# A change to a kernel

A Trainium2 kernel in raw Bass. Each change is traced through the code before it is run; then its result is given, and at the end why.

## The inputs

From the reference program:

~~~python
kernel_name = 'mk_decoder_postln_d1_seqx_r8_7aa371'
~~~

The reference program's inputs, by name, type and shape:

~~~text
x: float32 [2, 256, 256]
ctx_512: float32 [2, 512, 64]
L0_attn_Wq_down: float32 [64, 256]
L0_attn_bq_down: float32 [64]
L0_attn_Wkv_down: float32 [64, 256]
L0_attn_bkv_down: float32 [64]
L0_attn_Wq_up: float32 [128, 64]
L0_attn_bq_up: float32 [128]
L0_attn_Wk_up: float32 [128, 64]
L0_attn_bk_up: float32 [128]
L0_attn_Wv_up: float32 [256, 64]
L0_attn_bv_up: float32 [256]
L0_attn_Wo: float32 [256, 256]
L0_attn_bo: float32 [256]
L0_xattn_Wq: float32 [2048, 256]
L0_xattn_w_kc_q: float32 [16, 128, 192]
L0_xattn_w_kc_kv: float32 [16, 128, 64]
L0_xattn_W_qr: float32 [16, 192, 64]
L0_xattn_W_kr: float32 [16, 64, 64]
L0_xattn_Wo: float32 [256, 2048]
L0_ffn_gate: float32 [8, 256]
L0_ffn_expert_bias: float32 [8]
L0_ffn_w1: float32 [8, 128, 256]
L0_ffn_w2: float32 [8, 256, 128]
L0_ffn_w3: float32 [8, 128, 256]
L0_ffn_shared_w1: float32 [128, 256]
L0_ffn_shared_w2: float32 [256, 128]
L0_ffn_shared_w3: float32 [128, 256]
~~~

## The kernel

This version passes the check below. Parts that the changes do not touch are left out, as marked.

~~~python
from contextlib import ExitStack
import concourse.bass as bass
from concourse import mybir
F32 = mybir.dt.float32
F32R = mybir.dt.float32r
BF16 = mybir.dt.bfloat16
ACT = mybir.ActivationFunctionType
ALU = mybir.AluOpType
AX = mybir.AxisListType
P = 128
D = 256
T = 512
NT = T // P
SEQ = 256
NH = 16
HD = 16
NQUAD = NH // 4
NPAIR = NH // 2
LK = 512
DC = 64
NKC = LK // P
NE = 8
EPS = 1e-5
KROWS = 3 * HD
NUNIT = 2 * NPAIR
NGRP = 2 * NQUAD
# ... lines 27 to 29 left out
def product_slots():
    slots = {}
    for p in range(NPAIR):
        fast = p < 4
        i, j = (p // 2, 2 * (p % 2)) if fast else (p - 2, 1)
        for step, q, at in [("E", p + 2, j), ("M", p, j if fast else j + 1), ("G", p + 1, j + 1 if fast else j + 2)]:
            if q < NPAIR:
                slots.setdefault((i, at), []).append((step, q))
    return slots
# ... lines 39 to 45 stand in the diff
def decoder_layer(nc, xT_in, pk_in, rope_in, spread_in, wE_in, wcT_in, wq_in, bv_up, xn_in, bo, wop_in, wu_in, sh_in,
                  kv_in, w13_in, w2_in, out):
    stack = ExitStack()
    with stack:
        def sb(name, shape, dt=F32, scope=stack):
            return scope.enter_context(nc.sbuf_tensor(name, shape, dt))
        def sem(name):
            return stack.enter_context(nc.semaphore(name))
# ... lines 54 to 56 left out
        pk = sb("pk", [P, PK], scope=cx)
        spread_f = sb("spread_f", [P, 4 * P], scope=cx)
# ... lines 59 to 69 stand in the diff
        xT = x1T
        M_sb = sb("M_sb", [P, 2, NPAIR, P])
        U_sb = sb("U_sb", [P, NPAIR, D])
        kv_dup = sb("kv_dup", [P, 2 * NKC, 2, DC])
        KA = sb("KA", [P, 2 * LK], F32R)
        KB = sb("KB", [DC + 4, 2 * LK], F32R)
# ... lines 76 to 125 left out
        late = ExitStack()
        ctxn = sb("ctxn", [P, NPAIR, T], scope=late)
        x2 = sb("x2", [P, NT, D], scope=late)
        x2T = sb("x2T", [P, 2, T], scope=late)
# ... lines 130 to 139 left out
        before = sb("before", [P, NE, NE], scope=late)
        gexp = sb("gexp", [P, NT, NE], scope=late)
        gsc = sb("gsc", [P, 4, NT, NE], scope=late)
        cmp = sb("cmp", [P, NT, NE, 2, NE], scope=late)
        w13T = sb("w13T", [P, NE, 2, 2, P], BF16, scope=late)
        w2T = sb("w2T", [P, NE, D], BF16, scope=late)
# ... lines 146 to 156 stand in the diff
        ld_pk = sem("ld_pk")
        ld_rope = sem("ld_rope")
# ... lines 159 to 165 left out
        ld_wu = [sem(f"ld_wu{g}") for g in range(4)]
        ld_moe = sem("ld_moe")
# ... lines 168 to 174 stand in the diff
        lat_ps = sem("lat_ps")
        lat_sb = sem("lat_sb")
# ... lines 177 to 196 left out
        exp_sb = sem("exp_sb")
        pv_done = sem("pv_done")
        ct_sb = sem("ct_sb")
        sum_ps = sem("sum_ps")
        sums_sb = sem("sums_sb")
# ... lines 202 to 210 left out
        U_out = sem("U_out")
# ... lines 212 to 217 left out
        r_sb = [sem(f"r_sb{k}") for k in range(3)]
# ... lines 219 to 221 left out
        rstd_sb = [sem(f"rstd_sb{k}") for k in range(3)]
        norm_sb = [sem(f"norm_sb{k}") for k in range(3)]
        nT_ps = [sem(f"nT_ps{k}") for k in range(2)]
        nT_sb = [sem(f"nT_sb{k}") for k in range(2)]
        q_ps = sem("q_ps")
# ... lines 227 to 245 stand in the diff
        gexp_sb = sem("gexp_sb")
        route = [sem(f"route{b}") for b in range(2)]
# ... lines 248 to 252 left out
        xe_dve = sem("xe_dve")
# ... lines 254 to 261 left out
        def _(sp):
# ... lines 263 to 272 left out
            sp.dma_start(bv_row[:], bv_up.rearrange("(a n) -> a n", a=1).broadcast_to([P, D])).then_inc(ld_bv, 16)
# ... lines 274 to 276 left out
            sp.dma_start(x_nat[:], xn_in).then_inc(ld_xn, 16)
            sp.dma_start(bo_row[:], bo.rearrange("(a n) -> a n", a=1).broadcast_to([P, D])).then_inc(ld_bo, 16)
# ... lines 279 to 290 left out
        def _(pool):
            g = nc.gpsimd
            pool.dma_start(kvp[:], kv_in).then_inc(ld_kv, 16)
            g.memset(ident[:], 0.0).then_inc(consts, 1)
# ... lines 295 to 310 stand in the diff
            g.memset(V1[:, :, :, HD:HD + 1], 1.0).then_inc(v_init, 1)
# ... lines 312 to 314 left out
            for kq in range(2):
                pool.wait_ge(half_sb, kq + 1)
                g.tensor_tensor(rtmp[:, kq, 1, :].rearrange("p (b t) -> p b t", b=2), dense[:, kq, 0, :].rearrange("p (b t) -> p b t", b=2),
                                rope[:, 0:1, :].broadcast_to([P, 2, SEQ]), ALU.mult).then_inc(rot_cos, 1)
            for kq in range(2):
                pool.wait_ge(rot_sin, kq + 1)
                pool.wait_ge(rot_cos, kq + 1)
                g.tensor_tensor(dense[:, kq, 1, :], rtmp[:, kq, 0, :], rtmp[:, kq, 1, :], ALU.add).then_inc(rot_sb, 1)
            pool.wait_ge(ld_kv, 16)
            for b in range(2):
                bs = slice(NKC * b, NKC * b + NKC)
                H = DC // 2
                g.tensor_tensor(kv_tmp[:, bs, 0:H], kv_raw[:, bs, H:DC], kvs_sb[:, :, 0:H], ALU.mult).then_inc(kv_rot, 1)
                g.tensor_tensor(kv_tmp[:, bs, H:DC], kv_raw[:, bs, 0:H], kvs_sb[:, :, H:DC], ALU.mult).then_inc(kv_rot, 1)
                g.tensor_tensor(kv_dup[:, bs, 0, :], kv_raw[:, bs, :], kvc_sb[:], ALU.mult).then_inc(kv_rot, 1)
                pool.wait_ge(kv_rot, 5 * b + 3)
                g.tensor_tensor(kv_dup[:, bs, 0, :], kv_dup[:, bs, 0, :], kv_tmp[:, bs, :], ALU.add).then_inc(kv_rot, 1)
# ... lines 332 to 338 stand in the diff
            pool.wait_ge(ld_bo, 16)
            pool.wait_ge(ld_xn, 16)
            for t in range(NT):
                g.tensor_tensor(x_nat[:, t, :], x_nat[:, t, :], bo_row[:], ALU.add).then_inc(xbo, 1)
            def reciprocal_root(k, t):
                pool.wait_ge(mv_sb[k], t + 1)
# ... lines 345 to 361 stand in the diff
                g.affine_select(out=pick_f[:], in_=pick_f[:], pattern=[[-1, NE]], compare_op=ALU.not_equal, fill=1.0,
                                base=-NE * part, channel_multiplier=1).then_inc(pick_set, 1)
# ... lines 364 to 366 left out
            pool.wait_ge(exp_sb, 4 * NGRP)
            pool.dma_start(w13T[:], w13_in).then_inc(ld_moe, 16)
            pool.dma_start(w2T[:], w2_in).then_inc(ld_moe, 16)
            g.memset(before[:], 1.0).then_inc(const2, 1)
# ... lines 371 to 400 stand in the diff
                pool.wait_ge(gates_sb, k // 2 + 1)
                e = 4 * (k // 2) + 2 + k % 2
                g.tensor_tensor(xe[:, 1, e], x2T[:, :, SEQ:2 * SEQ], gates[:, k % 2, :].unsqueeze(1).broadcast_to([P, 2, SEQ]),
                                ALU.mult).then_inc(xe_pool, 1)
            scaled(0)
            scaled(1)
            scaled(2)
            for t in range(2):
                reciprocal_root(2, t)
            scaled(3)
# ... lines 411 to 417 stand in the diff
            if b == 0:
                return xe_dve, e + 1
            k = 2 * (e // 4) + e % 2 + 1
            return (xe_pool, k) if e // 2 % 2 else (xe_dve, NE + k)
# ... lines 422 to 424 left out
        def _(pe):
            def bank(k):
                return ps[:, k, :]
# ... lines 428 to 439 left out
            for swap in range(2):
                for kq in range(2):
                    rows = slice(DC * kq, DC * kq + DC)
                    pe.matmul(bank(4 + 2 * kq + swap), WuT[rows, swap, :], lat[rows, :], start=True, stop=True).then_inc(up_ps, 1)
# ... lines 444 to 495 left out
            def attn_maxT(i):
                if i == 0:
                    pe.wait_ge(consts, 2)
                pe.wait_ge(mpad_sb, i + 1)
                pe.wait_ge(M_out, 2 if i == 0 else min(NPAIR, i + 3))
# ... lines 501 to 504 left out
            def attn_exp(i, pr):
# ... lines 506 to 509 left out
                if n >= 1:
                    pe.wait_ge(exp_sb, 2 * n)
# ... lines 512 to 518 left out
            def attn_pv(i):
                b, g = i // NQUAD, i % NQUAD
                pe.wait_ge(exp_sb, 4 * i + 4)
# ... lines 522 to 524 left out
                if i >= 1:
                    pe.wait_ge(sums_sb, i)
                for kc in range(2):
                    for hh in range(4):
                        mm = pe.matmul(ps[32 * hh:32 * hh + 32, 4, 0:SEQ], V1[:, 2 * b + kc, 4 * g + hh, :],
                                       probs[:, i % 2, hh, kc * SEQ:(kc + 1) * SEQ], start=(kc == 0), stop=(kc == 1),
                                       tile_position=(0, 32 * hh))
                mm.then_inc(pv_done, 1)
# ... lines 533 to 539 stand in the diff
                pe.wait_ge(cn_sb, NQUAD * (t // 2 + 1))
# ... lines 541 to 546 left out
            def normed_T(k, src, t, bank_no):
                pe.wait_ge(norm_sb[k], t + 1)
                for c in range(2):
                    mm = pe.transpose(ps[:, bank_no, c * P:(c + 1) * P], src[:, t, c * P:(c + 1) * P], ident[:])
                mm.then_inc(nT_ps[k], 1)
            def context_T(b):
                if b == 0:
                    pe.wait_ge(kv_rot, 10)
                    pe.wait_ge(consts, 2)
# ... lines 556 to 610 left out
            for i in range(NGRP + 1):
                for j in range(4):
# ... lines 613 to 639 left out
                    if i == 6 and j == 1:
                        pe.wait_ge(E_out, NPAIR)
# ... lines 642 to 645 left out
                    if i == 7 and j == 2:
                        pe.wait_ge(G_out, NPAIR)
# ... lines 648 to 651 left out
                    if i == 8 and j < 2:
                        if j == 0:
                            pe.wait_ge(max_sb, 2 * NGRP)
# ... lines 655 to 657 left out
            def query(n):
                b, p = n // NPAIR, n % NPAIR
                if n == 0:
                    pe.wait_ge(nT_sb[0], 2)
                    pe.wait_ge(U_out, NPAIR // 2)
                    pe.wait_ge(M_out, NPAIR)
                if n == NPAIR:
# ... lines 665 to 742 stand in the diff
                    mm.then_inc(proj_ps[1], 1)
# ... lines 744 to 752 left out
            def gates_T(b, o):
                pe.wait_ge(route[b], 9)
                for u in range(2):
                    mm = pe.transpose(o[0:2 * NE, u * P:(u + 1) * P], ghl[:, 2 * b + u, :].bitcast(F32), ident[:])
                mm.then_inc(rows_ps, 1)
            def spread_gates(b, v):
                pe.wait_ge(rows_sb, b + 1)
# ... lines 760 to 766 stand in the diff
                    pe.wait_ge(nT_sb[1], NT)
                if b == 0 and v >= 2:
                    pe.wait_ge(xe_dve, 2 * v - 2)
                if b == 1 and v == 2:
                    pe.wait_ge(xe_dve, NE + 2)
# ... lines 772 to 777 left out
            def base_rows(b, u):
                pe.matmul(ps[:, 2 + b, u * D:(u + 1) * D], ident[:], x2[:, 2 * b + u, :], start=(u == 0), stop=False,
# ... lines 780 to 791 stand in the diff
                    sem_, count = xe_ready(b, e)
                    pe.wait_ge(sem_, count)
                for w in range(2):
                    for c in range(2):
                        if e < 0:
                            lhsT, rhs = sw13T[:, w, c, :], x2T[:, c, b * SEQ:(b + 1) * SEQ]
                        else:
                            lhsT, rhs = w13T[:, e, w, c, :], xe[:, b, e, c, :]
                        mm = pe.matmul(ps[:, up_bank(q), w * SEQ:(w + 1) * SEQ], lhsT, rhs, start=(c == 0), stop=(c == 1))
                mm.then_inc(up_done, 1)
            def down(q):
# ... lines 803 to 811 left out
                                       stop=(e == NE - 1), skip_group_check=True)
# ... lines 813 to 828 stand in the diff
                        if n == 3 and r == 0:
                            pe.wait_ge(mT_sb, NGRP)
                        if n == 4 and r == 0:
                            pe.wait_ge(r_sb[0], 3)
                        attn_proj(n - 1, ps[:, 7, 0:D], (2 * r, 2 * r + 1))
                    if n == 5 and r in (1, 3):
                        if r == 1:
                            pe.wait_ge(r_sb[0], NT)
                        else:
                            pe.wait_ge(nT_sb[0], 3)
                        normed_T(0, x1, 2 + r // 2, 7)
                    if n == NE + 4:
                        out_proj(0, 2 * r)
                        out_proj(0, 2 * r + 1)
# ... lines 843 to 886 stand in the diff
            up(1)
            up(2)
            base_rows(0, 1)
            up(3)
# ... lines 891 to 918 left out
        def _(act):
# ... lines 920 to 922 left out
            for kq in range(2):
                act.wait_ge(up_ps, kq + 1)
                a.activation(dhi[:, kq, 0, :], ps[:, 4 + 2 * kq, :], ACT.Identity,
                             bias=bias_u[:, 2 * kq:2 * kq + 1]).then_inc(hi_sb, 1)
            def half_out(kq):
                act.wait_ge(lo_sb, kq + 1)
                a.activation(dense[:, kq, 0, :], ps[:, 4 + 2 * kq, :], ACT.Identity,
                             bias=bias_u[:, 2 * kq:2 * kq + 1]).then_inc(half_sb, 1)
# ... lines 931 to 984 left out
            def normed_T(k, dst, t, bank_no):
                act.wait_ge(nT_ps[k], t + 1)
                a.activation(dst[:, :, t * P:(t + 1) * P], ps[:, bank_no, 0:D].rearrange("p (c q) -> p c q", c=2),
                             ACT.Copy).then_inc(nT_sb[k], 1)
# ... lines 989 to 991 left out
            for i in range(NGRP + 1):
                for j in range(4):
# ... lines 994 to 1020 left out
                    if i == 8 and j >= 2:
                        normed_T(0, x1T, j - 2, 8 - j)
            def query_hi(n):
                act.wait_ge(q_ps, n + 1)
                for rows in range(2):
                    for hh in range(2):
# ... lines 1027 to 1039 stand in the diff
                             scale=0.5).then_inc(gexp_sb, 1)
            def gates_T(b, o):
# ... lines 1042 to 1044 left out
                a.activation(gate_rows[0:2 * NE, b, :], o[0:2 * NE, 0:SEQ], ACT.Copy).then_inc(rows_sb, 1)
            def gates_out(v):
# ... lines 1047 to 1049 left out
                a.activation(gates[:].rearrange("p k q -> p (k q)"), ps[:, gates_bank(1, v), :], ACT.Copy).then_inc(gates_sb, 1)
            def silu(q):
                act.wait_ge(up_done, q + 1)
# ... lines 1053 to 1070 stand in the diff
                        attn_sums_out(NGRP - 3 + n)
                    if n < 2 and r == 2:
# ... lines 1073 to 1090 stand in the diff
            normed_T(1, x2T, 3, 1)
            silu(4)
# ... lines 1093 to 1103 left out
        def _(dve):
            v = nc.vector
            v.memset(busy[:], 1.0).then_inc(busy_set, 1)
            v.memset(KB[:].bitcast(F32), 1.0).then_inc(ones_ready, 1)
            dve.wait_ge(ld_pk, 16)
            def half_lo(kq):
                dve.wait_ge(hi_sb, kq + 1)
                v.scalar_tensor_tensor(out=dlo[:, kq, 0, :], in0=ps[:, 4 + 2 * kq, :], scalar=bias_u[:, 2 * kq:2 * kq + 1],
                                       in1=dhi[:, kq, 0, :].bitcast(F32), op0=ALU.add, op1=ALU.subtract).then_inc(lo_sb, 1)
            def sine(kq):
# ... lines 1114 to 1116 left out
                v.scalar_tensor_tensor(out=rtmp[:, kq, 0, :].rearrange("p (b t) -> p b t", b=2),
                                       in0=ps[:, 5 + 2 * kq, :].rearrange("p (b t) -> p b t", b=2),
                                       scalar=bias_u[:, 2 * kq + 1:2 * kq + 2],
                                       in1=rope[:, 1:2, :].broadcast_to([P, 2, SEQ]), op0=ALU.add, op1=ALU.mult).then_inc(rot_sin, 1)
            def rotated_lo(kq):
                dve.wait_ge(hi_sb, 2 + kq + 1)
                v.tensor_tensor(dlo[:, kq, 1, :], dense[:, kq, 1, :], dhi[:, kq, 1, :].bitcast(F32),
                                ALU.subtract).then_inc(lo_sb, 1)
# ... lines 1125 to 1149 left out
            def attn_norm(i):
                b, g = i // NQUAD, i % NQUAD
                dve.wait_ge(sums_sb, i + 1)
                if i >= 1:
                    dve.wait_ge(cn_sb, i)
                v.reciprocal(rcp[:], sums[:]).then_inc(rcp_sb, 1)
                dve.wait_ge(rcp_sb, i + 1)
                c = slice(b * SEQ, (b + 1) * SEQ)
                v.tensor_tensor(CN[:, g, c], CT[:, g, c], rcp[:], ALU.mult).then_inc(cn_sb, 1)
            def norm_stats(k, t, src, base):
                if k < 2:
                    dve.wait_ge(proj_ps[k], t + 1)
                else:
                    dve.wait_ge(down_done, LAST0 + 1 if t < 2 else len(JOBS))
                if base is not None:
                    v.tensor_tensor(resid[:, t, :], src, base[:, t, :], ALU.add).then_inc(r_sb[k], 1)
                    dve.wait_ge(r_sb[k], t + 1)
                    src = resid[:, t, :]
                v.bn_stats(stats[:, t, :], src).then_inc(st_sb[k], 1)
                dve.wait_ge(st_sb[k], t + 1)
                v.bn_aggr(mv[:, k, t, :], stats[:, t, :]).then_inc(mv_sb[k], 1)
            def norm_apply(k, t, dst, src=None):
                dve.wait_ge(rstd_sb[k], t + 1)
                v.tensor_scalar(dst[:, t, :], resid[:, t, :] if src is None else src, mv[:, k, t, 0:1], rstd[:, k, t, 1:2], ALU.subtract,
                                ALU.mult).then_inc(norm_sb[k], 1)
            def attn_max(i, pr):
# ... lines 1176 to 1178 left out
                v.tensor_reduce(mneg[:, i % 2, :, 2 * pr:2 * pr + 2].rearrange("p u h -> p h u"),
                                ps[:, 0:2, :].rearrange("p h (u k) -> p h u k", u=2), AX.X, ALU.max,
                                negate=True).then_inc(max_sb, 1)
# ... lines 1182 to 1192 left out
            def max_rows(i):
# ... lines 1194 to 1196 left out
                v.tensor_tensor(q, ps[:, 7, :].rearrange("p (s q) -> p s q", s=2), q.bitcast(F32), ALU.add).then_inc(mT_sb, 1)
# ... lines 1198 to 1223 left out
            def query_lo(n):
                for hh in range(2):
                    dve.wait_ge(qhi_sb, 4 * n + 4)
                    h = slice(DC * hh, DC * hh + DC)
                    v.tensor_tensor(QB[0:DC, n % NQ, hh, :], ps[h, query_bank(n), 0:SEQ], QA[h, n % NQ, hh, :].bitcast(F32),
# ... lines 1229 to 1258 stand in the diff
                if b == 0:
                    dve.wait_ge(ld_sh, 16)
                    dve.wait_ge(const2, 2)
                v.tensor_scalar(gsc[:, 1, ts], gexp[:, ts], 0.5, 0.5, ALU.mult, ALU.add).then_inc(route[b], 1)
                dve.wait_ge(route[b], 1)
                v.tensor_tensor(gsc[:, 2, ts], gsc[:, 1, ts], ebias.unsqueeze(1).broadcast_to([P, 2, NE]), ALU.add).then_inc(route[b], 1)
                dve.wait_ge(route[b], 2)
                mine = gsc[:, 2, ts, :].unsqueeze(3).broadcast_to([P, 2, NE, NE])
                other = gsc[:, 2, ts, :].unsqueeze(2).broadcast_to([P, 2, NE, NE])
                v.tensor_tensor(cmp[:, ts, :, 1, :], other, mine, ALU.is_equal).then_inc(route[b], 1)
                v.tensor_tensor(cmp[:, ts, :, 0, :], other, mine, ALU.is_gt).then_inc(route[b], 1)
                dve.wait_ge(route[b], 3)
                v.tensor_tensor(cmp[:, ts, :, 1, :], cmp[:, ts, :, 1, :], before[:].unsqueeze(1).broadcast_to([P, 2, NE, NE]),
                                ALU.mult).then_inc(route[b], 1)
                dve.wait_ge(route[b], 5)
                v.tensor_reduce(gsc[:, 0, ts], cmp[:, ts].rearrange("p t e s j -> p t e (s j)"), AX.X, ALU.add).then_inc(route[b], 1)
                dve.wait_ge(route[b], 6)
                v.scalar_tensor_tensor(out=gsc[:, 3, ts], in0=gsc[:, 0, ts], scalar=1.5, in1=gsc[:, 1, ts], op0=ALU.is_lt,
                                       op1=ALU.mult).then_inc(route[b], 1)
                dve.wait_ge(route[b], 7)
                v.tensor_copy(ghl[:, ts, 0:NE], gsc[:, 3, ts]).then_inc(route[b], 1)
                dve.wait_ge(route[b], 8)
                v.tensor_tensor(ghl[:, ts, NE:2 * NE], gsc[:, 3, ts], ghl[:, ts, 0:NE].bitcast(F32), ALU.subtract).then_inc(route[b], 1)
            def scaled(b, e):
                k = e % 2
                dve.wait_ge(gates_ps, 4 * b + e // 2 + 1)
                v.tensor_tensor(xe[:, b, e], x2T[:, :, b * SEQ:(b + 1) * SEQ],
                                ps[:, gates_bank(b, e // 2), k * SEQ:(k + 1) * SEQ].unsqueeze(1).broadcast_to([P, 2, SEQ]),
# ... lines 1287 to 1338 stand in the diff
                dst = hsh[:, b, :] if e < 0 else hid[:, q % 3, :]
                if q >= 3:
                    dve.wait_ge(down_done, q - 2)
                v.tensor_tensor(dst, sil[:, q % 3, :], ps[:, up_bank(q), SEQ:2 * SEQ], ALU.mult).then_inc(hid_sb, 1)
# ... lines 1343 to 1409 left out
        at = slice(DC * kq, DC * kq + DC)
# ... lines 1411 to 1416 left out
    for at in (KROWS, KROWS + 1, 64 + KROWS, 64 + KROWS + 1):
# ... lines 1418 to 1454 left out
~~~

## The check

Each version is built for the chip and then run in the instruction-level simulator with its race detector on. The run must end, and the outputs must be finite and agree with the reference within bounds. A version can fail by a data race, a semaphore race, a deadlock, NaN or inf, wrong values, a read of memory that it has not written, or a refusal by the build. The simulator fills memory that was never written with NaN and refuses most reads of bytes that still belong to an earlier tile. The race detector takes semaphore waits and drains, with what follows from them, as order. Queue order serves between TensorE's matmuls and transposes, except in the row-tile case below; on another engine it does not order a compute instruction's write after an earlier compute instruction's read, whatever the distance. It also counts as data races, when nothing orders them, two engines on one PSUM bank and 32-partition quadrant, reads included; two matmuls from different row tiles of one tiling mode into one bank and quadrant; and two Pool instructions in which different Q7 cores both read or both write the same 16 partitions, the cores being counted from each operand's start partition. A wait on an engine's compute instruction covers its earlier compute instructions. Most reads of SBUF or PSUM bytes last written under another tensor's name are refused, padding included.

## Change 1, to the kernel above

~~~diff
--- before.py
+++ after.py
@@ -39,7 +39,11 @@
 PRODUCTS = product_slots()
 SH = 792
 LAG = 2
-NQ = 2 * LAG + 1
+NQ = 3
+OFF = 7
+def score_bank(u):
+    return u % 2 if u < 4 else (u - 2) % 3
+LAST_IN_BANK = [max([w for w in range(u) if score_bank(w) == score_bank(u)], default=-1) for u in range(4 * NUNIT)]
 JOBS = ([(0, -1)] + [(0, e) for e in range(4)] + [(1, -1)] + [(0, e) for e in range(4, NE)]
         + [(1, e) for e in range(NE)])
 LAST0 = 9
@@ -59,11 +63,10 @@
         busy = sb("busy", [P, 2 * P], BF16, scope=cx)
         cx.close()
         probs = sb("probs", [P, 2, NKC, 512])
+        PT = probs[:].rearrange("p s k q -> p (s k) q")
         ident = sb("ident", [P, P])
-        ones64 = sb("ones64", [P, DC])
         eps_col = sb("eps_col", [P, 1])
         mhalf = sb("mhalf", [P, 1])
-        own_rows = sb("own_rows", [4, 2])
         x_nat = sb("x_nat", [P, NT, D])
         x1 = sb("x1", [P, NT, D])
         x1T = sb("x1T", [P, 2, T])
@@ -146,11 +149,10 @@
         sb("behind_moe", [P, 4416 - 3072], scope=late)
         QA = sb("QA", [P, NQ, 2, SEQ], F32R, scope=late)
         QB = sb("QB", [DC + 4, NQ, 2, SEQ], F32R, scope=late)
-        xmneg = sb("xmneg", [P, 4, 2, 2], scope=late)
-        xmhi = sb("xmhi", [P, 4, 2, 2], F32R, scope=late)
-        xmsplit = sb("xmsplit", [P, 4, 2, 2, 2], scope=late)
-        psums = sb("psums", [P, 2, 512], scope=late)
-        xrcp = sb("xrcp", [P, 2, SEQ], scope=late)
+        xmneg = sb("xmneg", [P, 3, 4], scope=late)
+        xsum = sb("xsum", [P, 3, 4], scope=late)
+        xrcp = sb("xrcp", [P, 3, 4], scope=late)
+        xp = sb("xp", [P, 3, 4, LK], scope=late)
         late.close()
         ps = stack.enter_context(nc.psum_tensor("ps", [P, 8, 512], F32))
         ld_x = sem("ld_x")
@@ -168,7 +170,6 @@
         ld_sh = sem("ld_sh")
         busy_set = sem("busy_set")
         consts = sem("consts")
-        mask_set = sem("mask_set")
         ones_ready = sem("ones_ready")
         spread_sb = sem("spread_sb")
         mpad_zero = sem("mpad_zero")
@@ -227,19 +228,15 @@
         qhi_sb = sem("qhi_sb")
         qlo_sb = sem("qlo_sb")
         qzero = sem("qzero")
-        xmax_ps = sem("xmax_ps")
+        xs_ps = sem("xs_ps")
         xmax_sb = sem("xmax_sb")
-        xmhi_sb = sem("xmhi_sb")
-        xmsplit_sb = sem("xmsplit_sb")
-        xmT_ps = sem("xmT_ps")
-        xm_sb = sem("xm_sb")
-        xexp_ps = sem("xexp_ps")
         xexp_sb = sem("xexp_sb")
-        xadd_sb = sem("xadd_sb")
-        xlast_sb = sem("xlast_sb")
-        xsum_done = sem("xsum_done")
+        xrcp_sb = sem("xrcp_sb")
+        xnorm_sb = sem("xnorm_sb")
+        xT_ps = sem("xT_ps")
+        xT_act = sem("xT_act")
+        xT_dve = sem("xT_dve")
         xpv_done = sem("xpv_done")
-        xrcp_sb = sem("xrcp_sb")
         ctxn_sb = sem("ctxn_sb")
         const2 = sem("const2")
         gate_ps = sem("gate_ps")
@@ -295,16 +292,8 @@
             pool.wait_ge(consts, 1)
             g.affine_select(out=ident[:], in_=ident[:], pattern=[[-1, P]], compare_op=ALU.not_equal, fill=1.0,
                             base=0, channel_multiplier=1).then_inc(consts, 1)
-            g.memset(ones64[:], 1.0).then_inc(consts, 1)
             g.memset(eps_col[:], EPS).then_inc(consts, 1)
             g.memset(mhalf[:], -0.5).then_inc(consts, 1)
-            g.memset(own_rows[:], 1.0).then_inc(mask_set, 1)
-            pool.wait_ge(mask_set, 1)
-            g.affine_select(out=own_rows[:], in_=own_rows[:], pattern=[[-2, 2]], compare_op=ALU.is_ge, fill=0.0,
-                            base=0, channel_multiplier=1).then_inc(mask_set, 1)
-            pool.wait_ge(mask_set, 2)
-            g.affine_select(out=own_rows[:], in_=own_rows[:], pattern=[[2, 2]], compare_op=ALU.is_ge, fill=0.0,
-                            base=1, channel_multiplier=-1).then_inc(mask_set, 1)
             g.memset(mpad[:], 0.0).then_inc(mpad_zero, 1)
             g.memset(V1[:], 0.0).then_inc(v_init, 1)
             pool.wait_ge(v_init, 1)
@@ -332,7 +321,7 @@
                 pool.wait_ge(kv_rot, 5 * b + 4)
                 g.tensor_copy(kv_dup[:, bs, 1, :], kv_dup[:, bs, 0, :]).then_inc(kv_rot, 1)
             g.memset(sel[:], 0.0).then_inc(consts, 1)
-            pool.wait_ge(consts, 6)
+            pool.wait_ge(consts, 5)
             g.affine_select(out=sel[:].rearrange("p (g r) -> p g r", g=4), in_=sel[:].rearrange("p (g r) -> p g r", g=4),
                             pattern=[[-32, 4], [0, 32]], compare_op=ALU.not_equal, fill=1.0,
                             base=-HD, channel_multiplier=1).then_inc(consts, 1)
@@ -345,17 +334,14 @@
                 g.tensor_tensor(rstd[:, k, t, 0:1], mv[:, k, t, 1:2], eps_col[:], ALU.add).then_inc(ve_sb[k], 1)
                 pool.wait_ge(ve_sb[k], t + 1)
                 g.tensor_tensor(rstd[:, k, t, 1:2], rstd[:, k, t, 0:1], mhalf[:], ALU.pow).then_inc(rstd_sb[k], 1)
-            pool.wait_ge(consts, 7)
+            pool.wait_ge(consts, 6)
             for t in range(2):
                 reciprocal_root(0, t)
             pool.wait_ge(M_out, NPAIR)
             pool.wait_ge(U_out, NPAIR // 2)
-            def blank_maxima(n):
-                pool.wait_ge(q_ps, n + 1)
-                g.memset(QB[DC:DC + 4, n % NQ, :, :].bitcast(F32), 0.0).then_inc(qzero, 1)
-                pool.wait_ge(qzero, n + 1)
-            blank_maxima(0)
-            blank_maxima(1)
+            pool.wait_ge(rstd_sb[0], 2)
+            g.memset(QB[DC:DC + 4].bitcast(F32), 0.0).then_inc(qzero, 1)
+            pool.wait_ge(qzero, 1)
             g.memset(pick_f[:], 0.0).then_inc(pick_set, 1)
             for part in range(2):
                 pool.wait_ge(pick_set, part + 1)
@@ -371,30 +357,17 @@
             pool.wait_ge(const2, 1)
             g.affine_select(out=before[:], in_=before[:], pattern=[[1, NE], [-1, NE]], compare_op=ALU.is_gt, fill=0.0,
                             base=0, channel_multiplier=0).then_inc(const2, 1)
-            for n in range(NUNIT + LAG - 1):
-                m = n - LAG
-                if m >= 0:
-                    s = m % 2
-                    pool.wait_ge(xexp_sb, NKC * m + 2)
-                    if m >= 2:
-                        pool.wait_ge(xsum_done, m - 1)
-                    g.tensor_tensor(psums[:, s, :], probs[:, s, 0, :], probs[:, s, 1, :], ALU.add).then_inc(xadd_sb, 1)
-                    for kc in range(2, NKC):
-                        pool.wait_ge(xexp_sb, NKC * m + kc + 1)
-                        pool.wait_ge(xadd_sb, 3 * m + kc - 1)
-                        g.tensor_tensor(psums[:, s, :], psums[:, s, :], probs[:, s, kc, :], ALU.add).then_inc(xadd_sb, 1)
-                if n + 2 < NUNIT:
-                    if m >= 0:
-                        pool.wait_ge(xadd_sb, 3 * m + 3)
-                    else:
-                        pool.wait_ge(const2, 2)
-                    blank_maxima(n + 2)
-                if n in (3, 4):
-                    reciprocal_root(0, n - 1)
-                if n == NPAIR + LAG + 3:
-                    reciprocal_root(1, 0)
-                if n == NPAIR + LAG + 4:
-                    reciprocal_root(1, 1)
+            def xnorm(n, r):
+                pool.wait_ge(xrcp_sb, 2 * n + r // 2 + 1)
+                g.tensor_scalar(xp[:, n % 3, r, :], xp[:, n % 3, r, :], xrcp[:, n % 3, r:r + 1], None, ALU.mult).then_inc(xnorm_sb, 1)
+            pool.wait_ge(const2, 2)
+            for n in range(NUNIT):
+                if n in (4, 5):
+                    reciprocal_root(0, n - 2)
+                if n in (NE + 5, NE + 6):
+                    reciprocal_root(1, n - NE - 5)
+                for r in range(4):
+                    xnorm(n, r)
             reciprocal_root(1, 2)
             reciprocal_root(1, 3)
             def scaled(k):
@@ -411,7 +384,7 @@
             for t in (2, 3):
                 reciprocal_root(2, t)
         def up_bank(q):
-            return 4 + q % 3
+            return (5, 6, 4)[q % 3]
         def gates_bank(b, v):
             return (7, 6)[v % 2] if b == 0 else (7, 1)[v % 2]
         def xe_ready(b, e):
@@ -533,7 +506,7 @@
             def attn_sum(i):
                 b, g = i // NQUAD, i % NQUAD
                 if i == 0:
-                    pe.wait_ge(consts, 7)
+                    pe.wait_ge(consts, 6)
                 pe.wait_ge(ct_sb, i + 1)
                 pe.matmul(ps[:, 4, SEQ:2 * SEQ], sel[:], CT[:, g, b * SEQ:(b + 1) * SEQ], start=True, stop=True).then_inc(sum_ps, 1)
             def attn_proj(t, o, gs):
@@ -665,78 +638,56 @@
                     pe.wait_ge(nT_sb[0], 4)
                 if n >= 2:
                     pe.wait_ge(qlo_sb, 2 * n)
-                if n >= 3:
-                    pe.wait_ge(xm_sb, 2 * (n - 2))
                 for c in range(2):
                     mm = pe.matmul(ps[:, query_bank(n), 0:SEQ], M_sb[:, c, p, :], x1T[:, c, b * SEQ:(b + 1) * SEQ], start=(c == 0), stop=(c == 1))
                 mm.then_inc(q_ps, 1)
-            def xmax(n, r):
+            def xscores(n, r):
                 b = n // NPAIR
                 hh, qt = r // 2, r % 2
                 u = 4 * n + r
                 s = n % NQ
                 if r == 0:
-                    pe.wait_ge(qzero, n + 1)
                     pe.wait_ge(qhi_sb, 4 * n + 4)
                     pe.wait_ge(qlo_sb, 2 * n + 2)
-                if u >= 2:
-                    pe.wait_ge(xmax_sb, u - 1)
+                if u == 0:
+                    pe.wait_ge(qzero, 1)
+                if u == 4:
+                    pe.wait_ge(exp_sb, 4 * NGRP)
+                if LAST_IN_BANK[u] >= 0:
+                    pe.wait_ge(xexp_sb, LAST_IN_BANK[u] + 1)
                 q = slice(qt * P, qt * P + P)
-                o = bank(u % 2)
+                o = bank(score_bank(u))
                 pe.matmul(o, QA[:, s, hh, q], KA[:, b * LK:(b + 1) * LK], start=True, stop=False)
-                pe.matmul(o, QB[:, s, hh, q], KB[:, b * LK:(b + 1) * LK],
-                          start=False, stop=True).then_inc(xmax_ps, 1)
-            def xmaxT(n):
-                pe.wait_ge(xmsplit_sb, n + 1)
-                pe.wait_ge(qlo_sb, 2 * min(NUNIT, n + 3))
-                if n >= 1:
-                    pe.wait_ge(xm_sb, 2 * n)
-                for qt in range(2):
-                    mm = pe.transpose(ps[0:4, 6, qt * P:(qt + 1) * P],
-                                      xmsplit[:, n % 4, qt, :, :].rearrange("p h s -> p (h s)"), ident[:])
-                mm.then_inc(xmT_ps, 1)
-            def xexp(n, kc):
-                b = n // NPAIR
-                u = NKC * n + kc
-                s = n % NQ
+                pe.matmul(o, QB[:, s, hh, q], KB[:, b * LK:(b + 1) * LK], start=False, stop=True).then_inc(xs_ps, 1)
+            def xturn(t):
+                m, kc = t // 4, t % 4
                 if kc == 0:
-                    pe.wait_ge(xm_sb, 2 * n + 2)
-                if u == 0:
-                    pe.wait_ge(exp_sb, 4 * NGRP)
-                if u >= 2:
-                    pe.wait_ge(xexp_sb, u - 1)
-                k0 = b * LK + kc * P
-                o = bank(2 + u % 2)
-                pe.matmul(o, KA[:, k0:k0 + P], QA[:, s, :, :], start=True, stop=False)
-                pe.matmul(o, KB[:, k0:k0 + P], QB[:, s, :, :], start=False, stop=True).then_inc(xexp_ps, 1)
-            def xsum(n):
-                if n == NUNIT - 1:
-                    pe.wait_ge(xlast_sb, NKC - 1)
+                    pe.wait_ge(xnorm_sb, 4 * m + 4)
+                if t >= 2:
+                    pe.wait_ge(xT_dve if t % 2 else xT_act, t // 2)
+                for r in range(4):
+                    mm = pe.transpose(ps[:, 3 + 2 * (t % 2), r * P:(r + 1) * P], xp[:, m % 3, r, kc * P:(kc + 1) * P], ident[:])
+                mm.then_inc(xT_ps, 1)
+            def xpv(m):
+                b = m // NPAIR
+                pe.wait_ge(xT_act, 2 * m + 2)
+                pe.wait_ge(xT_dve, 2 * m + 2)
+                if m == 0:
+                    pe.wait_ge(sums_sb, NGRP)
                 else:
-                    pe.wait_ge(xadd_sb, 3 * n + 3)
-                for hh in range(2):
-                    mm = pe.matmul(ps[DC * hh:DC * hh + DC, 4 + n % 2, SEQ:2 * SEQ], ones64[:],
-                                   psums[:, n % 2, hh * SEQ:(hh + 1) * SEQ], start=True, stop=True)
-                mm.then_inc(xsum_done, 1)
-            def xpv(n, kc):
-                b = n // NPAIR
-                pe.wait_ge(xexp_sb, NKC * n + kc + 1)
-                if kc == 0 and n < 2:
-                    pe.wait_ge(sums_sb, NGRP)
-                if kc == 0 and n >= 2:
-                    pe.wait_ge(ctxn_sb, n - 1)
-                for hh in range(2):
-                    mm = pe.matmul(ps[DC * hh:DC * hh + DC, 4 + n % 2, 0:SEQ], kv_dup[:, NKC * b + kc, 0, :],
-                                   probs[:, n % 2, kc, hh * SEQ:(hh + 1) * SEQ], start=(kc == 0), stop=(kc == NKC - 1))
-                if kc == NKC - 1:
-                    mm.then_inc(xpv_done, 1)
+                    pe.wait_ge(ctxn_sb, m)
+                for kc in range(NKC):
+                    for hh in range(2):
+                        mm = pe.matmul(ps[DC * hh:DC * hh + DC, 4, 0:SEQ], kv_dup[:, NKC * b + kc, 0, :],
+                                       PT[:, (4 * m + kc) % 8, hh * SEQ:(hh + 1) * SEQ], start=(kc == 0), stop=(kc == NKC - 1))
+                mm.then_inc(xpv_done, 1)
             def out_proj(t, p):
                 o = ps[:, 7, 0:SEQ] if t < 2 else ps[:, t - 2, 0:SEQ]
                 pe.wait_ge(ctxn_sb, NPAIR * (t // 2) + p + 1)
                 if t == 1 and p == 0:
                     pe.wait_ge(r_sb[1], 1)
                 if t >= 2 and p == 0:
-                    pe.wait_ge(xmax_sb, 4 * NUNIT)
+                    pe.wait_ge(xexp_sb, 4 * NUNIT)
                     pe.matmul(o, ident[:], x1[:, t, :], start=True, stop=False)
                 mm = pe.matmul(o, ctxn[:, p, t * P:(t + 1) * P], U_sb[:, p, :], start=(p == 0 and t < 2), stop=(p == NPAIR - 1))
                 if p == NPAIR - 1:
@@ -760,7 +711,7 @@
                 if b == 0 and v == 0:
                     pe.wait_ge(pick_set, 5)
                 if b == 0 and v == 1:
-                    pe.wait_ge(xm_sb, 2 * NUNIT)
+                    pe.wait_ge(qlo_sb, 2 * NUNIT)
                 if b == 1 and v == 0:
                     pe.wait_ge(xe_dve, NE)
                 if b == 1 and v == 1:
@@ -780,12 +731,11 @@
                           skip_group_check=True)
             def up(q):
                 b, e = JOBS[q]
-                if q < 2:
-                    pe.wait_ge(ctxn_sb, NUNIT - 1 + q)
                 if q == 1:
                     pe.wait_ge(ld_moe, 32)
+                    pe.wait_ge(xe_dve, NE)
                 if q == 2:
-                    pe.wait_ge(xe_dve, NE)
+                    pe.wait_ge(ctxn_sb, NUNIT)
                 if q >= 3:
                     pe.wait_ge(hid_sb, q - 2)
                 if e >= 0:
@@ -813,16 +763,17 @@
                 mm.then_inc(down_done, 1)
             query(0)
             query(1)
-            for n in range(NUNIT + LAG):
+            for n in range(NUNIT + 2):
                 for r in range(4):
+                    t = 4 * n + r - OFF
                     if n == 0 and r % 2 == 0:
                         attn_exp(NGRP - 1, r // 2)
                     if n < 3 and r == 0:
                         attn_sum(NGRP - 3 + n)
                     if n < NUNIT:
-                        xmax(n, r)
-                    if LAG <= n < NUNIT + LAG:
-                        xexp(n - LAG, r)
+                        xscores(n, r)
+                    if r == 0 and n + 2 < NUNIT:
+                        query(n + 2)
                     if n < 2 and r == 2:
                         attn_pv(NGRP - 2 + n)
                     if n in (3, 4) and r < 2:
@@ -843,44 +794,40 @@
                     if n == NE + 5 and r >= 1:
                         for p in range(3 * (r - 1), min(3 * r, NPAIR)):
                             out_proj(1, p)
+                    if n == NE + 6 and r == 1:
+                        pe.wait_ge(r_sb[1], 2)
+                        normed_T(1, x2, 0, 7)
                     if n == NE + 6 and r == 3:
-                        normed_T(1, x2, 0, 7)
-                    if n == NE + 7 and r == 1:
                         pe.wait_ge(nT_sb[1], 1)
                         normed_T(1, x2, 1, 7)
-                    if n == NE + 7 and r == 3:
+                    if n == NE + 7 and r == 1:
                         gate_scores(0, ps[:, 7, 0:SEQ])
-                    if n == NUNIT:
-                        out_proj(2, r)
-                        out_proj(3, r)
-                    if n == NUNIT and r == 2:
+                    if n == NUNIT and r in (1, 2):
+                        for p in (2 * r - 2, 2 * r - 1):
+                            out_proj(2, p)
+                            out_proj(3, p)
+                    if n == NUNIT and r == 3:
+                        out_proj(2, 4)
+                        out_proj(3, 4)
                         gates_T(0, ps[:, 7, 0:SEQ])
-                    if n == NUNIT and r == 3:
+                    if n == NUNIT + 1 and r == 0:
+                        out_proj(2, 5)
+                        out_proj(3, 5)
                         spread_gates(0, 0)
                     if n == NUNIT + 1 and r == 1:
-                        out_proj(2, 4)
-                        out_proj(3, 4)
                         spread_gates(0, 1)
+                    if n == NUNIT + 1 and r == 2:
+                        out_proj(2, 6)
+                        out_proj(3, 6)
                     if n == NUNIT + 1 and r == 3:
-                        out_proj(2, 5)
-                        out_proj(3, 5)
                         spread_gates(0, 2)
-                    if r == 1 and 1 <= n <= NUNIT:
-                        xmaxT(n - 1)
-                    if r == 3 and n + 2 < NUNIT:
-                        query(n + 2)
-                if n >= LAG + 1:
-                    for kc in range(NKC):
-                        xpv(n - LAG - 1, kc)
-                    xsum(n - LAG - 1)
+                    if r == 3 and n >= 2:
+                        xpv(n - 2)
+                    if 0 <= t < 4 * NUNIT:
+                        xturn(t)
+            up(0)
             spread_gates(0, 3)
-            for kc in range(NKC):
-                xpv(NUNIT - 1, kc)
-            xsum(NUNIT - 1)
-            out_proj(2, 6)
-            out_proj(3, 6)
-            up(0)
-            pe.wait_ge(xexp_sb, NKC * NUNIT)
+            pe.wait_ge(xexp_sb, 4 * NUNIT)
             base_rows(0, 0)
             out_proj(2, 7)
             out_proj(3, 7)
@@ -1027,13 +974,20 @@
                         h = slice(DC * hh, DC * hh + DC)
                         o = h if rows == 0 else slice(DC * (1 - hh), DC * (1 - hh) + DC)
                         a.activation(QA[o, n % NQ, hh, :], ps[h, query_bank(n), 0:SEQ], ACT.Copy).then_inc(qhi_sb, 1)
-            def xexp(n, kc):
-                u = NKC * n + kc
-                act.wait_ge(xexp_ps, u + 1)
-                if kc == 0 and n >= 2:
-                    act.wait_ge(xpv_done, n - 1)
-                    act.wait_ge(xadd_sb, 3 * n - 3)
-                a.activation(probs[:, n % 2, kc, :], ps[:, 2 + u % 2, :], ACT.Exp).then_inc(xexp_sb, 1)
+            def xexp(u):
+                n, r = u // 4, u % 4
+                act.wait_ge(xmax_sb, u + 1)
+                if r == 0 and n >= 3:
+                    act.wait_ge(xT_ps, 4 * (n - 2))
+                a.activation(xp[:, n % 3, r, :], ps[:, score_bank(u), :], ACT.Exp, bias=xmneg[:, n % 3, r:r + 1],
+                             accum_out=xsum[:, n % 3, r:r + 1]).then_inc(xexp_sb, 1)
+            def xturn(t):
+                act.wait_ge(xT_ps, t + 1)
+                if t == 0:
+                    act.wait_ge(pv_done, NGRP)
+                if t % 4 == 0 and t >= 8:
+                    act.wait_ge(xpv_done, t // 4 - 1)
+                a.activation(PT[:, t % 8, :], ps[:, 3, :], ACT.Copy).then_inc(xT_act, 1)
             def gate_exp(b, o):
                 act.wait_ge(gate_ps, b + 1)
                 a.activation(gexp[:, 2 * b:2 * b + 2].rearrange("p a b -> p (a b)"), o[:, 0:2 * NE], ACT.Tanh,
@@ -1053,18 +1007,13 @@
                 if q >= 3:
                     act.wait_ge(hid_sb, q - 2)
                 a.activation(sil[:, q % 3, :], ps[:, up_bank(q), 0:SEQ], ACT.Silu).then_inc(sil_sb, 1)
-            def maxima_rows(n):
-                act.wait_ge(xmT_ps, n + 1)
-                for hh in range(2):
-                    a.activation(QB[DC:DC + 4, n % NQ, hh, :], ps[0:4, 6, 0:SEQ], ACT.Copy,
-                                 scale=own_rows[0:4, hh:hh + 1]).then_inc(xm_sb, 1)
-            act.wait_ge(mask_set, 3)
             query_hi(0)
             query_hi(1)
-            for n in range(NUNIT + LAG + 1):
+            for n in range(NUNIT + 2):
                 for r in range(4):
-                    if LAG <= n < NUNIT + LAG:
-                        xexp(n - LAG, r)
+                    u = 4 * n + r
+                    if 1 <= u <= 4 * NUNIT:
+                        xexp(u - 1)
                     if n == 0 and r % 2 == 0:
                         attn_exp(NGRP - 1, r // 2)
                     if n < 3 and r == 0:
@@ -1073,18 +1022,17 @@
                         attn_ct(NGRP - 2 + n)
                     if n == 5 and r in (1, 3):
                         normed_T(0, x1T, 2 + r // 2, 7)
-                    if r == 1 and 1 <= n <= NUNIT:
-                        maxima_rows(n - 1)
-                    if r == 3 and n + 2 < NUNIT:
+                    if r == 0 and n + 2 < NUNIT:
                         query_hi(n + 2)
-                    if n == NE + 6 and r == 3:
-                        normed_T(1, x2T, 0, 7)
+                    if n == NE + 6 and r in (1, 3):
+                        normed_T(1, x2T, r // 2, 7)
                     if n == NE + 7 and r == 1:
-                        normed_T(1, x2T, 1, 7)
-                    if n == NE + 7 and r == 3:
                         gate_exp(0, ps[:, 7, 0:SEQ])
-                    if n == NUNIT and r == 2:
+                    if n == NUNIT and r == 3:
                         gates_T(0, ps[:, 7, 0:SEQ])
+                    t = u - OFF
+                    if 0 <= t < 4 * NUNIT and t % 2 == 0:
+                        xturn(t)
             for q in range(4):
                 silu(q)
             normed_T(1, x2T, 2, 0)
@@ -1229,30 +1177,22 @@
                                     ALU.subtract).then_inc(qlo_sb, 1)
             def xmax(n, r):
                 u = 4 * n + r
-                hh, qt = r // 2, r % 2
-                dve.wait_ge(xmax_ps, u + 1)
-                v.tensor_reduce(xmneg[:, n % 4, qt, hh:hh + 1], ps[:, u % 2, :], AX.X, ALU.max,
-                                negate=True).then_inc(xmax_sb, 1)
-            def xmax_split(n):
-                dve.wait_ge(xmax_sb, 4 * n + 4)
-                if n >= 4:
-                    dve.wait_ge(xmT_ps, n - 3)
-                v.tensor_copy(xmhi[:, n % 4], xmneg[:, n % 4]).then_inc(xmhi_sb, 1)
-                dve.wait_ge(xmhi_sb, n + 1)
-                v.tensor_copy(xmsplit[:, n % 4, :, :, 0], xmhi[:, n % 4].bitcast(F32))
-                v.tensor_tensor(xmsplit[:, n % 4, :, :, 1], xmneg[:, n % 4], xmhi[:, n % 4].bitcast(F32),
-                                ALU.subtract).then_inc(xmsplit_sb, 1)
-            def xrecip(n):
-                dve.wait_ge(xsum_done, n + 1)
-                dve.wait_ge(xpv_done, n + 1)
-                if n >= 2:
-                    dve.wait_ge(ctxn_sb, n - 1)
-                v.reciprocal(xrcp[:, n % 2, :], ps[:, 4 + n % 2, SEQ:2 * SEQ]).then_inc(xrcp_sb, 1)
-            def xnorm(n):
-                b, p = n // NPAIR, n % NPAIR
-                dve.wait_ge(xrcp_sb, n + 1)
-                v.tensor_tensor(ctxn[:, p, b * SEQ:(b + 1) * SEQ], ps[:, 4 + n % 2, 0:SEQ], xrcp[:, n % 2, :],
-                                ALU.mult).then_inc(ctxn_sb, 1)
+                dve.wait_ge(xs_ps, u + 1)
+                v.tensor_reduce(xmneg[:, n % 3, r:r + 1], ps[:, score_bank(u), :], AX.X, ALU.max, negate=True).then_inc(xmax_sb, 1)
+            def xrecip(n, k):
+                dve.wait_ge(xexp_sb, 4 * n + 2 * k + 2)
+                v.reciprocal(xrcp[:, n % 3, 2 * k:2 * k + 2], xsum[:, n % 3, 2 * k:2 * k + 2]).then_inc(xrcp_sb, 1)
+            def xturn(t):
+                dve.wait_ge(xT_ps, t + 1)
+                if t == 1:
+                    dve.wait_ge(pv_done, NGRP)
+                if t % 4 == 1 and t >= 8:
+                    dve.wait_ge(xpv_done, t // 4 - 1)
+                v.tensor_copy(PT[:, t % 8, :], ps[:, 5, :]).then_inc(xT_dve, 1)
+            def context(m):
+                b, p = m // NPAIR, m % NPAIR
+                dve.wait_ge(xpv_done, m + 1)
+                v.tensor_copy(ctxn[:, p, b * SEQ:(b + 1) * SEQ], ps[:, 4, 0:SEQ]).then_inc(ctxn_sb, 1)
             def routing(b):
                 ts = slice(2 * b, 2 * b + 2)
                 dve.wait_ge(gexp_sb, b + 1)
@@ -1287,52 +1227,39 @@
                                 ALU.mult).then_inc(xe_dve, 1)
             query_lo(0)
             query_lo(1)
-            for n in range(NUNIT + LAG + 2):
-                if n == NPAIR + LAG + 3:
-                    norm_stats(1, 0, ps[:, 7, 0:SEQ], x1)
-                if n == NPAIR + LAG + 6:
-                    routing(0)
-                if n < NUNIT:
-                    xmax(n, 0)
-                if n == NPAIR + LAG + 4:
-                    norm_apply(1, 0, x2)
-                    norm_stats(1, 1, ps[:, 7, 0:SEQ], x1)
-                if n == NPAIR + LAG + 5:
-                    norm_apply(1, 1, x2)
-                if n in (4, 5):
-                    norm_apply(0, n - 2, x1)
-                if n < NUNIT:
-                    xmax(n, 1)
-                if n < NUNIT:
-                    xmax(n, 2)
-                if n < 3:
-                    attn_norm(NGRP - 3 + n)
-                if n < NUNIT:
-                    xmax(n, 3)
-                    xmax_split(n)
-                if n in (3, 4):
-                    norm_stats(0, n - 1, ps[:, 7, 0:D], x_nat)
-                if n >= LAG + 2:
-                    xrecip(n - LAG - 2)
-                    xnorm(n - LAG - 2)
-                if n + 2 < NUNIT:
-                    query_lo(n + 2)
-                if NUNIT <= n < NUNIT + 3:
-                    scaled(0, 2 * (n - NUNIT))
-                    scaled(0, 2 * (n - NUNIT) + 1)
-                if n == NUNIT + 2:
-                    scaled(0, NE - 2)
-                    scaled(0, NE - 1)
-                if n == NUNIT + 1:
-                    for kc in range(1, NKC):
-                        dve.wait_ge(xexp_sb, NKC * (NUNIT - 1) + kc + 1)
-                        if kc == 1:
-                            dve.wait_ge(xsum_done, NUNIT - 2)
-                        else:
-                            dve.wait_ge(xlast_sb, kc - 1)
-                        s = (NUNIT - 1) % 2
-                        v.tensor_tensor(psums[:, s, :], probs[:, s, 0, :] if kc == 1 else psums[:, s, :], probs[:, s, kc, :],
-                                        ALU.add).then_inc(xlast_sb, 1)
+            for n in range(NUNIT + 2):
+                for r in range(4):
+                    t = 4 * n + r - OFF
+                    if n < NUNIT:
+                        xmax(n, r)
+                    if r == 0 and n >= 3:
+                        context(n - 3)
+                    if r == 0 and n in (NE + 5, NE + 6):
+                        norm_stats(1, n - NE - 5, ps[:, 7, 0:SEQ], x1)
+                    if r == 1 and 1 <= n <= NUNIT:
+                        xrecip(n - 1, 1)
+                    if r == 3 and n < NUNIT:
+                        xrecip(n, 0)
+                    if 0 <= t < 4 * NUNIT and t % 2 == 1:
+                        xturn(t)
+                    if r == 2 and n < 3:
+                        attn_norm(NGRP - 3 + n)
+                    if r == 2 and n in (4, 5):
+                        norm_apply(0, n - 2, x1)
+                    if r == 2 and n in (NE + 5, NE + 6):
+                        norm_apply(1, n - NE - 5, x2)
+                    if r == 1 and n + 2 < NUNIT:
+                        query_lo(n + 2)
+                    if r == 3 and n in (3, 4):
+                        norm_stats(0, n - 1, ps[:, 7, 0:D], x_nat)
+                    if n == NUNIT and r == 2:
+                        routing(0)
+                    if n == NUNIT + 1 and r >= 1:
+                        scaled(0, 2 * r - 2)
+                        scaled(0, 2 * r - 1)
+            scaled(0, NE - 2)
+            scaled(0, NE - 1)
+            context(NUNIT - 1)
             def hidden(q):
                 dve.wait_ge(sil_sb, q + 1)
                 b, e = JOBS[q]
~~~

### Trace

1. The hunks in order.
- Constants: NQ 5→3, OFF=7, `score_bank` (banks 0, 1, 2), `LAST_IN_BANK`.
- SBUF: PT is a view of `probs`. ones64 and own_rows go. QA and QB shrink. xmhi, xmsplit and psums go. xsum and xp (3 slots × 4 × 512) arrive, and xmneg and xrcp are reshaped.
- Semaphores: mask_set and the old x-set go; xs_ps, xnorm_sb, xT_ps, xT_act and xT_dve arrive.
- Pool: `consts` waits drop by one, QB rows 64-67 are zeroed once, and xnorm runs in place.
- `up_bank` becomes (5, 6, 4).
- PE: xscores, transposes into banks 3 and 5, xpv in bank 4, and moved projections and gates.
- ACT: Exp with bias and accum_out, even turns. DVE: maxima, reciprocals, odd turns, context copies, reordered loop.

2. `consts`. Memset ident gives 1, affine 2, eps 3, mhalf 4, sel memset 5, sel affine 6. The waits are 5 before the affine and 6 in Pool and in `attn_sum`. ident still completes at 2, so the PE waits of 2 hold.

3. QB zero rows. Does the single memset clash with Pool's earlier work? It starts at partition 64, so its core count differs from that of full-height operations. `pool.wait_ge(rstd_sb[0], 2)` covers the preceding `reciprocal_root` and everything before it, and `pool.wait_ge(qzero, 1)` separates pick_f. `query_lo` writes only QB[0:DC], so all three slots keep the zeros. PE waits for qzero at u=0. KB's four ones rows then add zero, and the maximum enters through the Exp bias.

4. QA/QB slots. `query_hi(n+2)` writes slot (n-1)%3. It waits for q_ps n+3, and PE issues `query(n+2)` after `xscores(n,0)`, hence after all of xscores(n-1). A wait on an engine's compute instruction covers its earlier compute instructions. `query_lo` follows qhi_sb. For n=3, slot 0 is rewritten after the reads of unit 0. Closed.

5. Score banks. u=0..3 use 0,1,0,1; u=4..7 use 2,0,1,2. LAST_IN_BANK is -1,-1,0,1,-1,2,3,4, then u-3. u=5 waits for xexp_sb 3, which is ACT `xexp(2)` in its iteration 3. u=63 waits for 61. Each Exp waits for its maximum, so DVE and ACT never share a bank. The first use of bank 2 waits for `exp_sb, 4 * NGRP`.

6. xmneg, xsum, xrcp, xp. Exp(4n) for n≥3 waits for xT_ps 4(n-2), meaning all turns of unit n-3. Turn 4(n-3) waited for xnorm_sb 4(n-3)+4, which itself followed the reciprocals. So the xp, xsum and xrcp reuse is ordered. The xmneg write at u follows xs_ps u+1, whose scores waited for xexp_sb u-2, beyond unit n-3. The xrecip waits are 4n+2 and 4n+4, and Pool waits for 2n+1 and 2n+2, matching the increment order. `xnorm` reads SBUF only, with a [P,1] pointer scalar: legal for Pool.

7. Turns. t=0 (bank 3) is PE iteration 7; t=1 (bank 5) is iteration 8. t=2 waits for xT_act 1, t=3 for xT_dve 1, and t=62 and 63 for 31 each. Is bank 3 free at t=0? PE has passed exp_sb 32 at u=4. Bank 5 held the normed_T of t=1, and query(0) waited nT_sb[0] 2. `query_bank` is left out; its first units' banks are evacuated before xscores, by the qhi and qlo waits.

8. PT slots. The old probs of group 7 are read by `attn_pv(7)` at n=1,r=2. ACT t=0 and DVE t=1 both wait for pv_done 8. t=8 and t=9 wait for xpv_done 1, and t=12 and 13 for 2. xpv(0) waits for xT_act 2 and xT_dve 2; xpv(15) for 32 each. Column r*P equals hh*SEQ + qt*P, the layout xpv reads. The bytes are written under `probs`, the same tensor.

9. Bank 4. xpv(0) waits for sums_sb 8, and attn_sum(7) followed ct_sb 8. xpv(m) waits for ctxn_sb m, given by context(m-1) at DVE n=m+2,r=0. PE is then at n=m+2,r=3. No cycle.

10. Can the main ring stall? For unit m, xrecip(m,1) runs at DVE n=m+1,r=1, then Pool norms, then PE turn 4m at n=m+1,r=3. DVE at n=m+1,r=0 needs xpv(m-2), which is PE n=m,r=3. Turn 4m+3 is at n=m+2,r=2, before xpv(m) at r=3. At n=3, `xexp(12)` wants xT_ps 4, PE iteration 10. All point backwards.

11. Pool interleaving. `reciprocal_root(0,2)` sits before xnorm(4), after xnorm(3,3), which needs DVE n=4,r=1. norm_apply(0,2) is DVE n=4,r=2. mv_sb[0] 3 came at n=3,r=3. For n=5, norm_stats(0,3) ran at n=4,r=3 and norm_apply(0,3) at n=5,r=2; PE wants it at n=5,r=3. The layer-1 pair at 13 and 14 fits likewise: stats at r=0, apply at r=2. PE transposes the first x2 tile at 14,r=1 and the second at 14,r=3, after norm_sb[1] 2.

12. Tail. At n=16,r=1 out_proj(2,0) waits for xexp_sb 64, and ACT does xexp(63) at n=16,r=0. p=4 needs ctxn 13 (DVE n=15), p=5 needs 14 (n=16,r=0), p=6 needs 15 (n=17,r=0, after xpv(14) at PE n=16,r=3). gates_T at 16,r=3 follows routing at DVE 16,r=2. DVE turn 59 precedes routing, and PE issues it at 16,r=2. Gate spreads 0, 1, 2 are PE 17 r=0,1,3, and scaled pairs are DVE 17 r=1,2,3. The third spread needs xe_dve 2. Spread 3 needs xe_dve 4.

13. up banks. up(0) in bank 5 has no wait of its own. Its last reader is DVE turn 63, and xpv(15) on PE waited for xT_dve 32. up(1) in bank 6 waits for xe_dve 8, so the gate reads are done. up(2) in bank 4 waits for ctxn_sb 16, and context(15) is not behind up(1) or up(2). base_rows in bank 2 follows xexp_sb 64; bank 3 was drained before xpv(15).

14. Space and overlay. QA to xp is 6144+6144+144+24576 = 37008 bytes, against 28928 before: 8080 more, less 264 for ones64 and own_rows. The total cannot be formed, since the allocations between are left out. xp's first write is chained through xs_ps to query(0), which waited for M_out and U_out. Does it overlay something attention reads until n=4? The printed lines do not name the tenants, so this stays open as the residual risk, along with the earlier QB memset.

15. Numerics. The bias is the fp32 negative row maximum, and sums come from the accumulator output that the Trainium skill's ScalarE activation tables page describes as adding fp32 results along the free dimension. Every row has a term near 1, so the reciprocal is finite.

16. No fault follows from the printed lines. The riskiest new access is the reuse of xp by ACT three units later. `act.wait_ge(xT_ps, 4 * (n - 2))` closes it against both Pool and PE. The unseen overlay and the space total hold back some confidence. The forecast is a pass.

Verdict before the run: it passes the check (chance of passing: 77 in 100).

### Result

The version passed the check. It also gave the right result on a Trainium2 chip.

## Why change 1 passed

A near version failed with a data race:

~~~text
RaceCondition: Serialization hazard (Pool instruction with Q7 core 4 writing SBUF partitions 64-79 then Pool instruction with Q7 core 0 writing SBUF partitions 64-79): the earlier instruction is Pool instruction #38 and engine Pool is only synchronized with Pool instructions through #37 when the current instruction issues; two Q7 cores both reading, or both writing, the same 16 SBUF partitions at the same time can corrupt data and hang the Pool engine (seen on trn2 hardware). Make the Pool engine wait for the earlier instruction's completion before it issues the current one.
Earlier instruction:
[cut]
~~~

From that version to this one:

~~~diff
--- before.py
+++ after.py
@@ -340,4 +340,5 @@
             pool.wait_ge(M_out, NPAIR)
             pool.wait_ge(U_out, NPAIR // 2)
+            pool.wait_ge(rstd_sb[0], 2)
             g.memset(QB[DC:DC + 4].bitcast(F32), 0.0).then_inc(qzero, 1)
             pool.wait_ge(qzero, 1)
~~~

The easiest place to break was the new Pool memset of `QB[DC:DC + 4]`. It starts at partition 64, and in a Pool compute instruction the Q7 cores are counted from the operand's start partition, so core 0 writes there. The full-height `reciprocal_root(0, 1)` just before it ends in an `ALU.pow` into `rstd`, where core 4 writes partitions 64-79. The two tensors differ, but the rule concerns two cores on the same 16 partitions. The rule comes from the check's text and the message. The Trainium skill's GPSIMD page adds that consecutive Pool instructions are no barrier between cores.

`pool.wait_ge(M_out, NPAIR)` and `pool.wait_ge(U_out, NPAIR // 2)` wait for other work. Without the added line nothing makes Pool wait for that pow before the memset. `pool.wait_ge(rstd_sb[0], 2)` waits for its completion and covers earlier Pool instructions. On the other side, `pool.wait_ge(qzero, 1)` orders the memset before the `pick_f` memset, whose partition count is not printed.

The near version differs only by that wait. Its message names #38 (core 4), then core 0, with Pool synchronized only through #37. The printed part names no tensors; #38 is likely the pow and #37 the add that `ve_sb` waits for. The near version on a chip: not run. This version gave the right result there.

The trace in hindsight. Step 3 decided it: it named the start at partition 64, the differing core count, and both waits around the memset.

Step 14 is false in "28928 before: 8080 more". The old set is 10240 + 10240 for QA and QB, 64 + 64 + 128 for xmneg, xmhi and xmsplit, 4096 for psums and 2048 for xrcp: 26880 bytes. The growth is 10128, or 9864 after the 264 bytes removed. The pass shows that it fits.

Step 7 rested on the left-out `query_bank`, and step 14 on unprinted tenants of the overlaid space. The simulator pass settles both doubts for the check.

To carry over. When a change adds a Pool instruction whose operand starts at a partition other than 0, check that a wait or an explicit drain on Pool orders it after each earlier Pool instruction with which different Q7 cores both read, or both write, the same 16 partitions, and the later ones behind it likewise, even when the tensors differ.
